# Six-layer cross network on 16384 rows of 4096 features

A Trainium2 kernel in raw Bass, and a series of changes to it. Each change is traced through the code, then its result is given.

Each layer's output equals the input row times a per-row scale plus a running sum of `b`, so the kernel computes six dot products per row, a short `tensor_tensor_scan` for the scale, and one multiply-add with `c_last`. The sync engine loads 128-row tiles into eight slots of `tiles`. Per batch of two tiles, the vector engine transposes chunks into `blocks`, the tensor engine forms `dots` and `turned`, the scalar engine makes `spread` and `growth`, and the vector engine scans and finishes the tiles, which the scalar queue stores. Setup borrows slots 7, 6 and 5 as `w_stage`, `b_stage` and `cw_prod`, and fills the PSUM buffer `scratch` five times to obtain `c_last` and `cw`. Semaphore counts order the engines, the slot reuse and the buffer reuse.

## The reference

~~~python
import numpy as np
import jax
import jax.numpy as jnp
def _softmax(x, axis=-1):
    return jax.nn.softmax(x, axis=axis)
def _gelu(x):
    return jax.nn.gelu(x, approximate=True)
def _silu(x):
    return jax.nn.silu(x)
def _sigmoid(x):
    return jax.nn.sigmoid(x)
def _layernorm(x, axis=-1, eps=1e-5):
    m = jnp.mean(x, axis=axis, keepdims=True)
    v = jnp.var(x, axis=axis, keepdims=True)
    return (x - m) / jnp.sqrt(v + eps)
def _scatter_add(tgt, idx, src, axis=0):
    return tgt.at[idx].add(src)
def _segment_sum(src, seg, n):
    return jax.ops.segment_sum(src, seg, n)
kernel_name = 'mk_rec_standalone_d1_rec_5a872a'
def setup_inputs(seed: int = 0):
    np.random.seed(seed)
    _w = jnp.asarray
    def _rec_inputs():
        import jax
        import jax.numpy as jnp
        _rk = jax.random.key(seed)
        r_inputs = -7.10856e-05 + 0.999911 * jax.random.normal(jax.random.fold_in(_rk, 1), (16384, 4096), jnp.float32)
        return r_inputs
    r_inputs = _rec_inputs()
    def _L0_rec_setup():
        import jax, jax.numpy as jnp
        import numpy as np
        B, D, L = (16384, 4096, 6)
        key = jax.random.key(seed)
        k_x, k_w = jax.random.split(key)
        inputs = jax.random.normal(k_x, (B, D), dtype=jnp.float32)
        bound = float(np.sqrt(6.0 / (D + 1)))
        w = jax.random.uniform(k_w, (L, D, 1), dtype=jnp.float32, minval=-bound, maxval=bound)
        b = jnp.zeros((L, D), dtype=jnp.float32)
        return {'inputs': inputs, 'w': w, 'b': b}
    _L0_rec_all = _L0_rec_setup()
    _L0_rec_in = {k: v for k, v in _L0_rec_all.items() if k in ('w', 'b', )}
    del _L0_rec_all
    return {
        "r_inputs": r_inputs,
        "L0_rec_w": _L0_rec_in["w"],
        "L0_rec_b": _L0_rec_in["b"],
    }
def reference(r_inputs, L0_rec_w, L0_rec_b):
    import jax
    import jax.numpy as jnp
    def _L0_rec_ref(inputs, w, b):
        import jax, jax.numpy as jnp
        import numpy as np
        B, D, L = (16384, 4096, 6)
        x0 = inputs
        def step(x, wb):
            wi, bi = wb
            xw = jnp.matmul(x, wi)
            x_new = x0 * xw + bi + x
            return (x_new, None)
        x, _ = jax.lax.scan(step, inputs, (w, b))
        return x
    y = _L0_rec_ref(r_inputs, L0_rec_w, L0_rec_b)
    return y
_drawn_inputs = setup_inputs
def setup_inputs(seed=0):
    import zlib
    import numpy as np
    out = dict(_drawn_inputs(seed))
    spreads = {'L0_rec_b': (0.0, 0.1)}
    factors = {}
    for name, (base, spread) in spreads.items():
        noise = np.random.default_rng([zlib.crc32(name.encode()), seed]).standard_normal(out[name].shape)
        drawn = base * np.exp(spread * noise) if base else spread * noise
        out[name] = jnp.asarray(drawn.astype(out[name].dtype))
    for name, factor in factors.items():
        out[name] = (out[name] * factor).astype(out[name].dtype)
    return out
~~~

## The kernel

This version passes the check below.

~~~python
from contextlib import ExitStack
import concourse.bass as bass
from concourse import mybir
F32 = mybir.dt.float32
ALU = mybir.AluOpType
ACT = mybir.ActivationFunctionType
P = 128
Q = 32
G = P // Q
TB = 2
BR = 4
KM = 2
NCHUNK = 4
LP = 8
BANK = 512
HALF_BANKS = 4
def cross_network(nc, x, w, b, out):
    rows, D = x.shape
    L = w.shape[0]
    n_tiles = rows // P
    n_batches = n_tiles // TB
    n_slots = BR * TB
    n_rounds = n_batches // BR
    CH = D // NCHUNK
    KB = CH // Q
    HALF = HALF_BANKS * BANK
    n_halves = D // HALF
    assert L <= LP and G * LP == Q and n_tiles % n_slots == 0 and D % HALF == 0 and CH % (Q * G) == 0
    w_rows = w.rearrange("l d a -> l (d a)")
    with ExitStack() as ctx:
        def sb(name, shape):
            return ctx.enter_context(nc.sbuf_tensor(name, shape, F32))
        def ps(name, shape):
            return ctx.enter_context(nc.psum_tensor(name, shape, F32))
        def sem(name):
            return ctx.enter_context(nc.semaphore(name))
        tiles = sb("tiles", [P, n_slots, D])
        blocks = sb("blocks", [P, NCHUNK, TB, CH])
        weights = sb("weights", [P, D // Q, Q])
        c_last = sb("c_last", [P, D])
        ones = sb("ones", [P, P])
        earlier = sb("earlier", [L, LP])
        ident = sb("ident", [L, LP])
        group_mask = sb("group_mask", [P, G])
        lanes = sb("lanes", [P, P // LP])
        layer_sel = sb("layer_sel", [P, KM, LP])
        cw_part = sb("cw_part", [L, n_halves])
        cw_sum = sb("cw_sum", [L, 1])
        cw_diag = sb("cw_diag", [L, LP])
        cw = sb("cw", [P, LP])
        spread = sb("spread", [P, TB, KM, G, Q])
        growth = sb("growth", [P, TB, LP])
        scale = sb("scale", [P, 2, TB, LP])
        w_stage = tiles[:, n_slots - 1, :]
        b_stage = tiles[0:L, n_slots - 2, :]
        cw_prod = tiles[0:L, n_slots - 3, :]
        dots = ps("dots", [P, TB, KM, Q])
        turned = ps("turned", [P, TB, LP])
        scratch = ps("scratch", [P, HALF])
        x_landed = [sem(f"x_landed{s}") for s in range(n_slots)]
        y_stored = [sem(f"y_stored{s}") for s in range(n_slots)]
        w_landed = [sem(f"w_landed{g}") for g in range(G)]
        b_landed = sem("b_landed")
        stage_zeroed = sem("stage_zeroed")
        ones_ready = sem("ones_ready")
        zeros_ready = sem("zeros_ready")
        masks_built = sem("masks_built")
        weights_ready = sem("weights_ready")
        group_mask_ready = sem("group_mask_ready")
        scratch_filled = sem("scratch_filled")
        products_summed = sem("products_summed")
        cw_summed = sem("cw_summed")
        cw_diag_ready = sem("cw_diag_ready")
        scratch_copied = sem("scratch_copied")
        blocks_ready = sem("blocks_ready")
        blocks_used = sem("blocks_used")
        dots_spread = sem("dots_spread")
        turned_ready = sem("turned_ready")
        growth_ready = sem("growth_ready")
        scale_ready = sem("scale_ready")
        tiles_done = sem("tiles_done")
        block = ctx.enter_context(nc.Block())
        @block.sync
        def _(sp):
            sp.dma_start(b_stage, b).then_inc(b_landed, 16)
            sp.dma_start(tiles[:, 0, :], x[0:P, :]).then_inc(x_landed[0], 16)
            sp.wait_ge(stage_zeroed, 2)
            for g in range(G):
                at = g * Q + g * LP
                sp.dma_start(w_stage[at:at + L, :], w_rows).then_inc(w_landed[g], 16)
            for s in range(1, n_slots):
                if s == n_slots - 3:
                    sp.wait_ge(products_summed, n_halves)
                    sp.wait_ge(weights_ready, 1)
                sp.dma_start(tiles[:, s, :], x[s * P:(s + 1) * P, :]).then_inc(x_landed[s], 16)
            with sp.Fori(1, n_rounds) as r:
                for s in range(n_slots):
                    sp.wait_ge(y_stored[s], r * 16)
                    sp.dma_start(tiles[:, s, :], x[bass.ds((r * n_slots + s) * P, P), :]).then_inc(x_landed[s], 16)
        @block.gpsimd
        def _(pool):
            nc.gpsimd.memset(w_stage[:, 0:D // 2], 0.0).then_inc(stage_zeroed, 1)
            nc.gpsimd.memset(layer_sel[:], 0.0).then_inc(zeros_ready, 1)
            nc.gpsimd.memset(ident[:], 0.0).then_inc(zeros_ready, 1)
            pool.wait_ge(ones_ready, 1)
            nc.gpsimd.affine_select(out=earlier[:], in_=ones[0:L, 0:LP], compare_op=ALU.is_ge, fill=0.0,
                                    base=-1, pattern=[[1, LP]], channel_multiplier=-1).then_inc(masks_built, 1)
            pool.wait_ge(zeros_ready, 2)
            nc.gpsimd.affine_select(out=ident[:], in_=ident[:], compare_op=ALU.not_equal, fill=1.0,
                                    base=0, pattern=[[-1, LP]], channel_multiplier=1).then_inc(masks_built, 1)
            for q in range(P // LP):
                m = q // G % KM
                nc.gpsimd.affine_select(out=layer_sel[:, m, :], in_=layer_sel[:, m, :],
                                        compare_op=ALU.not_equal, fill=1.0,
                                        base=-q * LP, pattern=[[-1, LP]],
                                        channel_multiplier=1).then_inc(masks_built, 1)
                pool.wait_ge(masks_built, 3 + q)
            nc.gpsimd.affine_select(out=lanes[:], in_=ones[:, 0:P // LP], compare_op=ALU.is_ge, fill=0.0,
                                    base=0, pattern=[[-LP, P // LP]],
                                    channel_multiplier=1).then_inc(masks_built, 1)
            pool.wait_ge(masks_built, 3 + P // LP)
            nc.gpsimd.affine_select(out=lanes[:], in_=lanes[:], compare_op=ALU.is_ge, fill=0.0,
                                    base=LP - 1, pattern=[[LP, P // LP]],
                                    channel_multiplier=-1).then_inc(masks_built, 1)
        @block.scalar
        def _(act):
            for h in range(n_halves):
                act.wait_ge(scratch_filled, h + 1)
                nc.scalar.copy(c_last[:, h * HALF:(h + 1) * HALF], scratch[:]).then_inc(scratch_copied, 1)
            act.wait_ge(scratch_filled, 2 * n_halves + 1)
            nc.scalar.copy(cw[:], scratch[:, 0:LP]).then_inc(scratch_copied, 1)
            def make_growth(batch, first=False):
                act.wait_ge(blocks_used, (batch + 1) * NCHUNK)
                if first:
                    act.wait_ge(group_mask_ready, 1)
                for g in range(G):
                    nc.scalar.activation(spread[:, :, :, g, :], dots[:], ACT.Copy,
                                         scale=group_mask[:, g:g + 1]).then_inc(dots_spread, 1)
                act.wait_ge(turned_ready, batch + 1)
                if not first:
                    act.wait_ge(scale_ready, batch * TB)
                nc.scalar.activation(growth[:], turned[:], ACT.Identity,
                                     bias=ones[:, 0:1]).then_inc(growth_ready, 1)
            def store(batch, round_, q):
                for t in range(TB):
                    s = q * TB + t
                    act.wait_ge(tiles_done, batch * TB + t + 1)
                    act.dma_start(out[bass.ds((round_ * n_slots + s) * P, P), :],
                                  tiles[:, s, :]).then_inc(y_stored[s], 16)
            make_growth(0, first=True)
            for q in range(1, BR):
                store(q - 1, 0, q - 1)
                make_growth(q)
            with act.Fori(1, n_rounds) as r:
                store(r * BR - 1, r - 1, BR - 1)
                make_growth(r * BR)
                for q in range(1, BR):
                    store(r * BR + q - 1, r, q - 1)
                    make_growth(r * BR + q)
            store(n_batches - 1, n_rounds - 1, BR - 1)
            for s in range(n_slots):
                act.wait_ge(y_stored[s], 16 * n_rounds)
        @block.vector
        def _(dve):
            nc.vector.memset(w_stage[:, D // 2:D], 0.0).then_inc(stage_zeroed, 1)
            nc.vector.memset(ones[:], 1.0).then_inc(ones_ready, 1)
            for g in range(G):
                dve.wait_ge(w_landed[g], 16)
            dve.wait_ge(stage_zeroed, 2)
            nc.vector.transpose(weights[:].rearrange("p k q -> p (k q)"), w_stage).then_inc(weights_ready, 1)
            for t in range(TB):
                dve.wait_ge(x_landed[t], 16)
                for c in range(NCHUNK):
                    last = nc.vector.transpose(blocks[:, c, t, :], tiles[:, t, c * CH:(c + 1) * CH])
                    if t == TB - 1:
                        last.then_inc(blocks_ready, 1)
            for h in range(n_halves):
                dve.wait_ge(scratch_filled, n_halves + h + 1)
                at = slice(h * HALF, (h + 1) * HALF)
                nc.vector.tensor_tensor_reduce(out=cw_prod[:, at], in0=scratch[0:L, :], in1=w_stage[0:L, at],
                                               scale=1.0, scalar=0.0, op0=ALU.mult, op1=ALU.add,
                                               accum_out=cw_part[:, h:h + 1]).then_inc(products_summed, 1)
            dve.wait_ge(products_summed, n_halves)
            nc.vector.reduce_sum(cw_sum[:], cw_part[:], mybir.AxisListType.X).then_inc(cw_summed, 1)
            dve.wait_ge(cw_summed, 1)
            dve.wait_ge(masks_built, 4 + P // LP)
            nc.vector.tensor_scalar(cw_diag[:], ident[:], cw_sum[:, 0:1], None, ALU.mult).then_inc(cw_diag_ready, 1)
            nc.vector.reduce_sum(group_mask[:], lanes[:].rearrange("p (i g) -> p g i", g=G),
                                 mybir.AxisListType.X).then_inc(group_mask_ready, 1)
            def transpose_chunk(batch, q, c):
                nc.vector.transpose(blocks[:, c, :, :].rearrange("p t n -> p (t n)"),
                                    tiles[:, q * TB:(q + 1) * TB, c * CH:(c + 1) * CH]
                                    ).then_inc(blocks_ready, 1)
            def scan(batch, q):
                dve.wait_ge(growth_ready, batch + 1)
                for t in range(TB):
                    nc.vector.tensor_tensor_scan(scale[:, q % 2, t, 0:L], growth[:, t, 0:L], cw[:, 0:L],
                                                 1.0, ALU.mult, ALU.add).then_inc(scale_ready, 1)
            def finish(batch, q, t):
                s = q * TB + t
                dve.wait_ge(scale_ready, batch * TB + t + 1)
                nc.vector.scalar_tensor_tensor(out=tiles[:, s, :], in0=tiles[:, s, :],
                                               scalar=scale[:, q % 2, t, L - 1:L], in1=c_last[:],
                                               op0=ALU.mult, op1=ALU.add).then_inc(tiles_done, 1)
            def transpose_and_finish(batch, q, landed):
                for s in range(q * TB, (q + 1) * TB):
                    dve.wait_ge(x_landed[s], landed)
                for c in range(NCHUNK):
                    dve.wait_ge(blocks_used, (batch - 1) * NCHUNK + c + 1)
                    transpose_chunk(batch, q, c)
                    if c == 1:
                        scan(batch - 1, (q - 1) % BR)
                    if c % 2 == 1:
                        finish(batch - 1, (q - 1) % BR, c // 2)
            dve.wait_ge(scratch_copied, n_halves + 1)
            for q in range(1, BR):
                transpose_and_finish(q, q, 16)
            with dve.Fori(1, n_rounds) as r:
                for q in range(BR):
                    transpose_and_finish(r * BR + q, q, r * 16 + 16)
            scan(n_batches - 1, BR - 1)
            for t in range(TB):
                finish(n_batches - 1, BR - 1, t)
        @block.tensor
        def _(pe):
            pe.wait_ge(b_landed, 16)
            pe.wait_ge(ones_ready, 1)
            pe.wait_ge(masks_built, 2)
            for h in range(2 * n_halves):
                if 1 <= h <= n_halves:
                    pe.wait_ge(scratch_copied, h)
                if h > n_halves:
                    pe.wait_ge(products_summed, h - n_halves)
                for c in range(HALF_BANKS):
                    at = (h % n_halves) * HALF + c * BANK
                    into = scratch[:, c * BANK:(c + 1) * BANK]
                    if h >= n_halves:
                        last = nc.tensor.matmul(into[0:L, :], earlier[:, 0:L], b_stage[:, at:at + BANK],
                                                start=True, stop=True)
                    else:
                        last = nc.tensor.matmul(into, ones[0:L, :], b_stage[:, at:at + BANK],
                                                start=True, stop=True)
                last.then_inc(scratch_filled, 1)
            pe.wait_ge(cw_diag_ready, 1)
            nc.tensor.matmul(scratch[:, 0:LP], ones[0:L, :], cw_diag[:], start=True,
                             stop=True).then_inc(scratch_filled, 1)
            pe.wait_ge(weights_ready, 1)
            parts = G // KM
            def batch_dots(batch, first=False):
                if not first:
                    pe.wait_ge(dots_spread, batch * G)
                for c in range(NCHUNK):
                    pe.wait_ge(blocks_ready, batch * NCHUNK + c + 1)
                    for k in range(0, KB, KM):
                        i = k // KM % parts
                        at = i * KM * Q
                        last = nc.tensor.matmul(dots[at:at + KM * Q, :, :, :],
                                                weights[:, c * KB + k:c * KB + k + KM, :],
                                                blocks[:, c, :, k * Q:(k + KM) * Q],
                                                start=(c == 0 and k < parts * KM),
                                                stop=(c == NCHUNK - 1 and k >= KB - parts * KM),
                                                tile_position=(0, at))
                    last.then_inc(blocks_used, 1)
                pe.wait_ge(dots_spread, batch * G + G)
                if not first:
                    pe.wait_ge(growth_ready, batch)
                else:
                    pe.wait_ge(masks_built, 4 + P // LP)
                for t in range(TB):
                    for m in range(KM):
                        last = nc.tensor.matmul(turned[:, t, :], spread[:, t, m, :, :], layer_sel[:, m, :],
                                                start=(m == 0), stop=(m == KM - 1))
                last.then_inc(turned_ready, 1)
            batch_dots(0, first=True)
            with pe.Fori(1, n_batches) as n:
                batch_dots(n)
_INS = ["r_inputs", "L0_rec_w", "L0_rec_b"]
def kernel(**inputs):
    import numpy as _np
    import concourse.bacc as _bacc
    from concourse import mybir as _mybir
    from concourse.bass_utils import run_bass_kernel_spmd as _run
    nc = _bacc.Bacc("TRN2", target_bir_lowering=False, num_devices=1)
    arrays, args = {}, []
    for name in _INS:
        a = _np.ascontiguousarray(inputs[name])
        arrays[f"in_{name}_dram"] = a
        args.append(nc.dram_tensor(f"in_{name}_dram", a.shape, _mybir.dt.from_np(a.dtype), kind="ExternalInput").ap())
    shape = tuple(arrays["in_r_inputs_dram"].shape)
    out = nc.dram_tensor("out_0_dram", shape, _mybir.dt.float32, kind="ExternalOutput").ap()
    cross_network(nc, *args, out)
    r = _run(nc, [arrays], core_ids=[0])
    return r.results[0]["out_0_dram"]
~~~

## The check

Each version is built for the chip and then run in the instruction-level simulator with its race detector on. The run must end, and the outputs must be finite and agree with the reference within bounds. A version can fail by a data race (a PSUM bank conflict among them), a semaphore race, a deadlock, NaN or inf, wrong values, a read of memory that it has not written, or a refusal by the build. The simulator fills memory that was never written with NaN and refuses most reads of bytes that still belong to an earlier tile.

## Change 1, to the kernel above

~~~diff
--- before.py
+++ after.py
@@ -82,15 +82,10 @@
         block = ctx.enter_context(nc.Block())
         @block.sync
         def _(sp):
-            sp.dma_start(b_stage, b).then_inc(b_landed, 16)
-            sp.dma_start(tiles[:, 0, :], x[0:P, :]).then_inc(x_landed[0], 16)
-            sp.wait_ge(stage_zeroed, 2)
-            for g in range(G):
-                at = g * Q + g * LP
-                sp.dma_start(w_stage[at:at + L, :], w_rows).then_inc(w_landed[g], 16)
-            for s in range(1, n_slots):
+            for s in range(n_slots):
                 if s == n_slots - 3:
                     sp.wait_ge(products_summed, n_halves)
+                    sp.wait_ge(scratch_filled, 2 * n_halves)
                     sp.wait_ge(weights_ready, 1)
                 sp.dma_start(tiles[:, s, :], x[s * P:(s + 1) * P, :]).then_inc(x_landed[s], 16)
             with sp.Fori(1, n_rounds) as r:
@@ -124,8 +119,13 @@
                                     channel_multiplier=-1).then_inc(masks_built, 1)
         @block.scalar
         def _(act):
+            act.dma_start(b_stage, b).then_inc(b_landed, 16)
+            act.wait_ge(stage_zeroed, 2)
+            for g in range(G):
+                at = g * Q + g * LP
+                act.dma_start(w_stage[at:at + L, :], w_rows).then_inc(w_landed[g], 16)
             for h in range(n_halves):
-                act.wait_ge(scratch_filled, h + 1)
+                act.wait_ge(scratch_filled, n_halves + h + 1)
                 nc.scalar.copy(c_last[:, h * HALF:(h + 1) * HALF], scratch[:]).then_inc(scratch_copied, 1)
             act.wait_ge(scratch_filled, 2 * n_halves + 1)
             nc.scalar.copy(cw[:], scratch[:, 0:LP]).then_inc(scratch_copied, 1)
@@ -168,14 +168,8 @@
                 dve.wait_ge(w_landed[g], 16)
             dve.wait_ge(stage_zeroed, 2)
             nc.vector.transpose(weights[:].rearrange("p k q -> p (k q)"), w_stage).then_inc(weights_ready, 1)
-            for t in range(TB):
-                dve.wait_ge(x_landed[t], 16)
-                for c in range(NCHUNK):
-                    last = nc.vector.transpose(blocks[:, c, t, :], tiles[:, t, c * CH:(c + 1) * CH])
-                    if t == TB - 1:
-                        last.then_inc(blocks_ready, 1)
             for h in range(n_halves):
-                dve.wait_ge(scratch_filled, n_halves + h + 1)
+                dve.wait_ge(scratch_filled, h + 1)
                 at = slice(h * HALF, (h + 1) * HALF)
                 nc.vector.tensor_tensor_reduce(out=cw_prod[:, at], in0=scratch[0:L, :], in1=w_stage[0:L, at],
                                                scale=1.0, scalar=0.0, op0=ALU.mult, op1=ALU.add,
@@ -212,6 +206,12 @@
                         scan(batch - 1, (q - 1) % BR)
                     if c % 2 == 1:
                         finish(batch - 1, (q - 1) % BR, c // 2)
+            for t in range(TB):
+                dve.wait_ge(x_landed[t], 16)
+                for c in range(NCHUNK):
+                    last = nc.vector.transpose(blocks[:, c, t, :], tiles[:, t, c * CH:(c + 1) * CH])
+                    if t == TB - 1:
+                        last.then_inc(blocks_ready, 1)
             dve.wait_ge(scratch_copied, n_halves + 1)
             for q in range(1, BR):
                 transpose_and_finish(q, q, 16)
@@ -227,20 +227,21 @@
             pe.wait_ge(ones_ready, 1)
             pe.wait_ge(masks_built, 2)
             for h in range(2 * n_halves):
-                if 1 <= h <= n_halves:
-                    pe.wait_ge(scratch_copied, h)
+                if h >= 1 and h <= n_halves:
+                    pe.wait_ge(products_summed, h)
                 if h > n_halves:
-                    pe.wait_ge(products_summed, h - n_halves)
+                    pe.wait_ge(scratch_copied, h - n_halves)
                 for c in range(HALF_BANKS):
                     at = (h % n_halves) * HALF + c * BANK
                     into = scratch[:, c * BANK:(c + 1) * BANK]
-                    if h >= n_halves:
+                    if h < n_halves:
                         last = nc.tensor.matmul(into[0:L, :], earlier[:, 0:L], b_stage[:, at:at + BANK],
                                                 start=True, stop=True)
                     else:
                         last = nc.tensor.matmul(into, ones[0:L, :], b_stage[:, at:at + BANK],
                                                 start=True, stop=True)
                 last.then_inc(scratch_filled, 1)
+            pe.wait_ge(scratch_copied, n_halves)
             pe.wait_ge(cw_diag_ready, 1)
             nc.tensor.matmul(scratch[:, 0:LP], ones[0:L, :], cw_diag[:], start=True,
                              stop=True).then_inc(scratch_filled, 1)
~~~

The change issues the `b_stage` and `w_stage` loads from the scalar queue, runs the `earlier` pass through `scratch` before the `ones` pass, and moves the first `blocks` transposes after the product setup. Two things are to be checked: whether each refill of `scratch` waits for the reader of its previous contents, and whether slots holding `b_stage`, `w_stage` and `cw_prod` are reloaded only after their last use.

`n_halves` is 2, so `scratch` is filled for h = 0 to 3 and once more from `cw_diag`. Fills 0 and 1 are now the `earlier` pass, read by `tensor_tensor_reduce` after `scratch_filled` 1 and 2. Fills 2 and 3 are the `ones` pass, read by the scalar copies after 3 and 4. The tensor engine waits for `products_summed` 1 before h = 1 and 2 before h = 2, for `scratch_copied` 1 before h = 3, and for `scratch_copied` 2 before the `cw_diag` matmul. Every refill follows the reader of the contents it replaces, in all four banks.

The sync engine issues slots 0 to 4 freely and at s = 5 waits for `products_summed` 2, `scratch_filled` 4 and `weights_ready` 1. Only the four fills read `b_stage`; only the transpose and the two products read `w_stage`; only the products write `cw_prod`. Those counts end all three uses before slots 5 to 7 are loaded.

The moved `blocks` transposes need only slots 0 and 1, which load without a wait, so no circle arises.

Verdict: it passes the check.

Result: the version passed the check.

## Change 2, to the kernel above

~~~diff
--- before.py
+++ after.py
@@ -89,7 +89,7 @@
                 at = g * Q + g * LP
                 sp.dma_start(w_stage[at:at + L, :], w_rows).then_inc(w_landed[g], 16)
             for s in range(1, n_slots):
-                if s == n_slots - 3:
+                if s == n_slots - 2:
                     sp.wait_ge(products_summed, n_halves)
                     sp.wait_ge(weights_ready, 1)
                 sp.dma_start(tiles[:, s, :], x[s * P:(s + 1) * P, :]).then_inc(x_landed[s], 16)
@@ -177,7 +177,7 @@
             for h in range(n_halves):
                 dve.wait_ge(scratch_filled, n_halves + h + 1)
                 at = slice(h * HALF, (h + 1) * HALF)
-                nc.vector.tensor_tensor_reduce(out=cw_prod[:, at], in0=scratch[0:L, :], in1=w_stage[0:L, at],
+                nc.vector.tensor_tensor_reduce(out=w_stage[0:L, at], in0=scratch[0:L, :], in1=w_stage[0:L, at],
                                                scale=1.0, scalar=0.0, op0=ALU.mult, op1=ALU.add,
                                                accum_out=cw_part[:, h:h + 1]).then_inc(products_summed, 1)
             dve.wait_ge(products_summed, n_halves)
~~~

The change writes the `tensor_tensor_reduce` product over `w_stage[0:L, at]` instead of `cw_prod` and moves the sync engine's wait from slot `n_slots - 3` to `n_slots - 2`. Two things are to be checked: whether the transpose into `weights` is ordered to finish reading `w_stage` before the product overwrites it, and whether slot `n_slots - 3` has no setup use left when its load is issued.

The vector engine issues the transpose that reads all of `w_stage` with `.then_inc(weights_ready, 1)`, then eight `blocks` transposes, then the first product, which now writes `w_stage[0:L, 0:2048]`. Between the two it waits for `x_landed[0]`, `x_landed[1]` and `scratch_filled` 3. The first two loads are issued before the sync engine waits for `weights_ready`. `scratch_filled` 3 rests on `b_landed`, `ones_ready`, `masks_built` and `scratch_copied`; the tensor engine's own `weights_ready` wait stands after the `cw_diag` matmul. No wait therefore carries the transpose's completion to the product, and its write to `tiles` is unordered against that read.

Slot 5 has lost its setup use, because no instruction names `cw_prod` any more. Its load may land at any time, and slots 6 and 7 still follow `products_summed` 2 and `weights_ready` 1.

The VectorE queue is a strict FIFO and eight transposes stand between, so a chip would have read the rows by then. The broken rule is the race detector's: program order on the vector engine is no synchronisation, and this is a data race.

Verdict: it fails with a data race.

Result: the version failed with a data race.

~~~text
RaceCondition: Single-core race (core 0)
WRITE(tiles) without proper synchronization with prior op READ(tiles) which is DVE instruction #3, but this WRITE is only synchronized with DVE instructions through #2.
Prior Instruction I-477 : DVE StreamTranspose wait:S[stage_zeroed]>=2 out=[dt.float32@weights_set:[[4096, 128], [1, 4096]]] in=[dt.float32@tiles_set+28672:[[32768, 128], [1, 4096]]]  update:S[weights_ready]++1
Current Instruction I-489 : DVE TENSOR_TENSOR_REDUCE wait:S[scratch_filled]>=3 out=[dt.float32@tiles_set+28672:[[32768, 6], [1, 2048]], dt.float32@cw_part_set:[[2, 6], [1, 1]]] in=[dt.float32@scratch_set:[[2048, 6], [1, 2048]], dt.float32@tiles_set+28672:[[32768, 6], [1, 2048]], 0, 1] isa_opcode=174 verify=True op_name=TENSOR_TENSOR_REDUCE rd1_en=True subdim=0 shape=CustomDveShape.TTSS imm2=0.0 row=1 perf_max=0 stateful=False 
~~~

## Change 3, to the kernel above

~~~diff
--- before.py
+++ after.py
@@ -53,7 +53,6 @@
         scale = sb("scale", [P, 2, TB, LP])
         w_stage = tiles[:, n_slots - 1, :]
         b_stage = tiles[0:L, n_slots - 2, :]
-        cw_prod = tiles[0:L, n_slots - 3, :]
         dots = ps("dots", [P, TB, KM, Q])
         turned = ps("turned", [P, TB, LP])
         scratch = ps("scratch", [P, HALF])
@@ -89,7 +88,7 @@
                 at = g * Q + g * LP
                 sp.dma_start(w_stage[at:at + L, :], w_rows).then_inc(w_landed[g], 16)
             for s in range(1, n_slots):
-                if s == n_slots - 3:
+                if s == n_slots - 2:
                     sp.wait_ge(products_summed, n_halves)
                     sp.wait_ge(weights_ready, 1)
                 sp.dma_start(tiles[:, s, :], x[s * P:(s + 1) * P, :]).then_inc(x_landed[s], 16)
@@ -174,10 +173,11 @@
                     last = nc.vector.transpose(blocks[:, c, t, :], tiles[:, t, c * CH:(c + 1) * CH])
                     if t == TB - 1:
                         last.then_inc(blocks_ready, 1)
+            dve.wait_ge(weights_ready, 1)
             for h in range(n_halves):
                 dve.wait_ge(scratch_filled, n_halves + h + 1)
                 at = slice(h * HALF, (h + 1) * HALF)
-                nc.vector.tensor_tensor_reduce(out=cw_prod[:, at], in0=scratch[0:L, :], in1=w_stage[0:L, at],
+                nc.vector.tensor_tensor_reduce(out=w_stage[0:L, at], in0=scratch[0:L, :], in1=w_stage[0:L, at],
                                                scale=1.0, scalar=0.0, op0=ALU.mult, op1=ALU.add,
                                                accum_out=cw_part[:, h:h + 1]).then_inc(products_summed, 1)
             dve.wait_ge(products_summed, n_halves)
@@ -208,19 +208,20 @@
                 for c in range(NCHUNK):
                     dve.wait_ge(blocks_used, (batch - 1) * NCHUNK + c + 1)
                     transpose_chunk(batch, q, c)
-                    if c == 1:
-                        scan(batch - 1, (q - 1) % BR)
-                    if c % 2 == 1:
-                        finish(batch - 1, (q - 1) % BR, c // 2)
+                finish(batch - 1, (q - 1) % BR, TB - 1)
+                scan(batch, q)
+                for t in range(TB - 1):
+                    finish(batch, q, t)
             dve.wait_ge(scratch_copied, n_halves + 1)
+            scan(0, 0)
+            for t in range(TB - 1):
+                finish(0, 0, t)
             for q in range(1, BR):
                 transpose_and_finish(q, q, 16)
             with dve.Fori(1, n_rounds) as r:
                 for q in range(BR):
                     transpose_and_finish(r * BR + q, q, r * 16 + 16)
-            scan(n_batches - 1, BR - 1)
-            for t in range(TB):
-                finish(n_batches - 1, BR - 1, t)
+            finish(n_batches - 1, BR - 1, TB - 1)
         @block.tensor
         def _(pe):
             pe.wait_ge(b_landed, 16)
~~~

The change writes the product over `w_stage` behind a `weights_ready` wait, drops `cw_prod`, moves the load guard one slot, and runs each batch's `scan` and first `finish` right after its own transposes. Two things are to be checked: whether the `growth_ready`, `tiles_done` and `blocks_used` waits form no cycle, and whether every batch gets one `scan` and one `finish` per tile, in `tiles_done` order.

For batch B the vector engine issues four `transpose_chunk` calls, `finish` of tile 1 of B-1, `scan` of B, then `finish` of tile 0 of B. The chunks wait for `blocks_used` 4(B-1)+c+1, from dots over chunks written one call earlier, or in setup for B = 1; their `x_landed` loads wait only for setup and for stores up to batch B-4. The scan waits for `growth_ready` B+1. `make_growth(B)` needs `blocks_used` 4B+4, fed by the chunks just written, and `scale_ready` 2B, from the preceding scan; it follows `store(B-1)`, which waits for `tiles_done` 2B. That increment is the `finish` placed ahead of the scan, so no circle closes.

Batch 0's scan and first `finish` precede the calls, calls 1 to 63 each add `finish`, `scan`, `finish`, and the closing line finishes tile 1 of batch 63. That is 64 scans and 128 finishes, tile t of B being increment 2B+t+1, the count `store` awaits.

The `growth_ready` chain also lies behind `blocks_ready` 4B+4 and `tiles_done` 2B, so neither the tile nor the `scale` half is overwritten early. The product waits for `weights_ready`, and slot 5 carries no setup data.

Verdict: it passes the check.

Result: the version passed the check.

## Change 4, to the kernel above

~~~diff
--- before.py
+++ after.py
@@ -53,7 +53,6 @@
         scale = sb("scale", [P, 2, TB, LP])
         w_stage = tiles[:, n_slots - 1, :]
         b_stage = tiles[0:L, n_slots - 2, :]
-        cw_prod = tiles[0:L, n_slots - 3, :]
         dots = ps("dots", [P, TB, KM, Q])
         turned = ps("turned", [P, TB, LP])
         scratch = ps("scratch", [P, HALF])
@@ -89,7 +88,7 @@
                 at = g * Q + g * LP
                 sp.dma_start(w_stage[at:at + L, :], w_rows).then_inc(w_landed[g], 16)
             for s in range(1, n_slots):
-                if s == n_slots - 3:
+                if s == n_slots - 2:
                     sp.wait_ge(products_summed, n_halves)
                     sp.wait_ge(weights_ready, 1)
                 sp.dma_start(tiles[:, s, :], x[s * P:(s + 1) * P, :]).then_inc(x_landed[s], 16)
@@ -174,10 +173,11 @@
                     last = nc.vector.transpose(blocks[:, c, t, :], tiles[:, t, c * CH:(c + 1) * CH])
                     if t == TB - 1:
                         last.then_inc(blocks_ready, 1)
+            dve.wait_ge(weights_ready, 1)
             for h in range(n_halves):
                 dve.wait_ge(scratch_filled, n_halves + h + 1)
                 at = slice(h * HALF, (h + 1) * HALF)
-                nc.vector.tensor_tensor_reduce(out=cw_prod[:, at], in0=scratch[0:L, :], in1=w_stage[0:L, at],
+                nc.vector.tensor_tensor_reduce(out=w_stage[0:L, at], in0=scratch[0:L, :], in1=w_stage[0:L, at],
                                                scale=1.0, scalar=0.0, op0=ALU.mult, op1=ALU.add,
                                                accum_out=cw_part[:, h:h + 1]).then_inc(products_summed, 1)
             dve.wait_ge(products_summed, n_halves)
~~~

The change writes the product over `w_stage[0:L, at]` after a new `weights_ready` wait, removes `cw_prod`, and moves the sync engine's guard to slot `n_slots - 2`. Two things are to be checked: whether slot `n_slots - 3` is free of setup data when its unguarded load lands, and whether every read of the original `w_stage` rows is complete before the product replaces them.

Setup places `b_stage` in slot 6 and `w_stage` in slot 7. The product's output is now `w_stage[0:L, at]`, and the name `cw_prod` is gone from both its definition and its only use. No setup instruction reads or writes slot 5, so its load at s = 5 meets nothing. At s = 6 the sync engine waits for `products_summed` 2 and `weights_ready` 1. The products read `scratch` after `scratch_filled` 3 and 4, so `products_summed` 2 also follows the fourth fill, the last reader of `b_stage`.

Two kinds of instruction read the original `w_stage`: the transpose into `weights`, over 128 partitions and 4096 columns, and the products. The transpose increments `weights_ready`, and the vector engine waits for 1 before the product loop, so that read has completed. Product h = 0 reads and replaces columns 0 to 2047 in one instruction with the same pattern; product h = 1 uses columns 2048 to 4095, which the first leaves alone.

The wait is on an increment from an instruction ahead of it in the same queue, and that transpose needs only `w_landed` and `stage_zeroed`.

Verdict: it passes the check.

Result: the version passed the check.

## Change 5, on top of change 3

~~~diff
--- before.py
+++ after.py
@@ -88,7 +88,7 @@
                 at = g * Q + g * LP
                 sp.dma_start(w_stage[at:at + L, :], w_rows).then_inc(w_landed[g], 16)
             for s in range(1, n_slots):
-                if s == n_slots - 2:
+                if s == n_slots - 3:
                     sp.wait_ge(products_summed, n_halves)
                     sp.wait_ge(weights_ready, 1)
                 sp.dma_start(tiles[:, s, :], x[s * P:(s + 1) * P, :]).then_inc(x_landed[s], 16)
~~~

The change moves the sync engine's waits on `products_summed` and `weights_ready` from before the load of slot `n_slots - 2` to before that of slot `n_slots - 3`. Two things are to be checked: whether those two semaphores can reach their counts with only the slots below `n_slots - 3` loaded, and whether the loads over `b_stage` and `w_stage` still follow the waits.

With the guard at s = 5, the sync engine has issued `b_stage`, the four `w_stage` loads and slots 0 to 4 before it waits. The transpose behind `weights_ready` needs `w_landed` and `stage_zeroed` 2, the latter from two memsets that wait for nothing. The products need `x_landed[0]` and `x_landed[1]` for the `blocks` transposes ahead of them, `weights_ready` 1, and `scratch_filled` 3 and 4. Those fills need `b_landed`, `ones_ready`, `masks_built` 2, `scratch_copied` 1 and 2 from scalar copies of fills 1 and 2, and `products_summed` 1. None of them depends on the load of an `x` tile into slot 5, 6 or 7, so `products_summed` reaches 2 and the guard opens.

Slots 6 and 7 are issued after s = 5 by the same sync program, hence after both waits. The second product follows the fourth fill, so `products_summed` 2 covers every matmul that reads `b_stage`; together with `weights_ready` 1 it covers the transpose and both products on `w_stage`.

Slot 5, whose load now waits as well, has no setup use in the version this starts from. Its load is merely later, and `x_landed[5]` still orders the first transpose of it.

Verdict: it passes the check.

Result: the version passed the check.

## Change 6, to the kernel above

~~~diff
--- before.py
+++ after.py
@@ -89,7 +89,7 @@
                 at = g * Q + g * LP
                 sp.dma_start(w_stage[at:at + L, :], w_rows).then_inc(w_landed[g], 16)
             for s in range(1, n_slots):
-                if s == n_slots - 3:
+                if s == n_slots - 2:
                     sp.wait_ge(products_summed, n_halves)
                     sp.wait_ge(weights_ready, 1)
                 sp.dma_start(tiles[:, s, :], x[s * P:(s + 1) * P, :]).then_inc(x_landed[s], 16)
~~~

The change moves the sync engine's waits on `products_summed` and `weights_ready` so that they precede the load of slot `n_slots - 2` instead of slot `n_slots - 3`. Two things are to be checked: whether the loads over `b_stage` and `w_stage` follow the last reads of those views, and whether the load of slot `n_slots - 3` is ordered against the writes to `cw_prod`.

Slots 6 and 7 hold `b_stage` and `w_stage`, and their loads come at s = 6 and s = 7, behind the moved waits. The products run after `scratch_filled` 3 and 4, so `products_summed` 2 follows the last matmul that reads `b_stage`; with `weights_ready` 1 it also covers the transpose and both products that read `w_stage`. Those two loads are ordered.

`cw_prod` is `tiles[0:L, n_slots - 3, :]`, rows 0 to 5 of slot 5. The sync engine now issues s = 5 with no wait, writing all 128 partitions of that slot and raising `x_landed[5]`. The first `tensor_tensor_reduce` writes `cw_prod[:, 0:2048]` after waits on `w_landed`, `stage_zeroed`, `x_landed[0]`, `x_landed[1]` and `scratch_filled` 3. The vector engine first waits for `x_landed[5]` in `transpose_and_finish(2, 2, 16)`, long after.

Two writes to the same bytes of `tiles` therefore have no order in either direction. If the product lands second, rows 640 to 645 of `x` are replaced by products of `b` and `w`, on a chip as well: a data race.

Verdict: it fails with a data race.

Result: the version failed with a data race.

~~~text
RaceCondition: Single-core race (core 0)
WRITE(tiles) without proper synchronization with prior op WRITE(tiles) that updates x_landed5 to 16, but this WRITE only waited on x_landed5 >= 0. The prior op is SDMA packets on HWDGE queue of SP (qSPDynamicHW) engines 0,1,2,3,4,5,6,7,8,9,10,11,12,13,14,15 (#10 on engine 0).
Prior Instruction I-63 :  SP DMACopy out=[dt.float32@tiles_set+20480:[[32768, 128], [1, 4096]]] in=[dt.float32@in_r_inputs_dram_set+2621440:[[4096, 128], [1, 4096]]] queue=qSPDynamicHW mode=Copy oob_is_err=True cce_op=AluOpType.bypass single_packet=False ant_dge_precooked=True  update:S[x_landed5]+=16
[cut]
~~~

## Change 7, to the kernel above

~~~diff
--- before.py
+++ after.py
@@ -174,10 +174,11 @@
                     last = nc.vector.transpose(blocks[:, c, t, :], tiles[:, t, c * CH:(c + 1) * CH])
                     if t == TB - 1:
                         last.then_inc(blocks_ready, 1)
+            dve.wait_ge(weights_ready, 1)
             for h in range(n_halves):
                 dve.wait_ge(scratch_filled, n_halves + h + 1)
                 at = slice(h * HALF, (h + 1) * HALF)
-                nc.vector.tensor_tensor_reduce(out=cw_prod[:, at], in0=scratch[0:L, :], in1=w_stage[0:L, at],
+                nc.vector.tensor_tensor_reduce(out=w_stage[0:L, at], in0=scratch[0:L, :], in1=w_stage[0:L, at],
                                                scale=1.0, scalar=0.0, op0=ALU.mult, op1=ALU.add,
                                                accum_out=cw_part[:, h:h + 1]).then_inc(products_summed, 1)
             dve.wait_ge(products_summed, n_halves)
~~~

The change adds a vector-engine wait on `weights_ready` and directs the elementwise output of `tensor_tensor_reduce` to `w_stage[0:L, at]` instead of `cw_prod`. Two things are to be checked: whether the transpose into `weights` has finished reading `w_stage` before the first product is written, and whether each half's product leaves intact the `w_stage` columns that the other half still has to read.

The transpose into `weights` reads all of `w_stage` and carries `.then_inc(weights_ready, 1)`. The new `dve.wait_ge(weights_ready, 1)` stands on the same engine, after the `blocks` transposes and ahead of the product loop. The increment fires when the transpose completes, so its read is over before any product is written. The wait cannot block for good, since the transpose is earlier in the queue and needs only `w_landed` and `stage_zeroed`.

`HALF` is 2048, so h = 0 works on columns 0 to 2047 and h = 1 on columns 2048 to 4095. Output and `in1` are the same slice, `w_stage[0:L, at]`, so each instruction replaces elements it alone still reads, and the other half's columns are untouched. The sums leave through `accum_out` into separate columns of `cw_part`, and nothing later reads the products themselves.

The sync engine's guard remains at s = 5 and waits for `products_summed` 2 and `weights_ready` 1. The load over slot 7 therefore comes after both product writes, and the load over `b_stage` after the four fills those products depend on.

Verdict: it passes the check.

Result: the version passed the check.

## Change 8, on top of change 3

~~~diff
--- before.py
+++ after.py
@@ -221,7 +221,9 @@
             with dve.Fori(1, n_rounds) as r:
                 for q in range(BR):
                     transpose_and_finish(r * BR + q, q, r * 16 + 16)
-            finish(n_batches - 1, BR - 1, TB - 1)
+            scan(n_batches - 1, BR - 1)
+            for t in range(TB):
+                finish(n_batches - 1, BR - 1, t)
         @block.tensor
         def _(pe):
             pe.wait_ge(b_landed, 16)
~~~

The change replaces the closing `finish` of tile `TB - 1` with a `scan` of the last batch and a `finish` of each of its `TB` tiles. Two things are to be checked: whether each tile of the last batch is scaled and shifted exactly once over the whole program, and whether the `tiles_done` counts that `store` awaits are reached only when the awaited tile is final.

In the version this starts from, `transpose_and_finish(63, 3, ...)` already ends with `scan(63, 3)` and `finish(63, 3, 0)`; only tile 1 of the last batch is left open. The new closing lines scan batch 63 again, finish tile 0 a second time, then finish tile 1. The second scan writes `scale[:, 1, 0, 0:6]`, and the first `finish(63, 3, 0)` reads element 5 of that row. The scan waits only for `growth_ready` 64, reached before the first scan; behind it lies `store(62)` with `tiles_done` 126, while that `finish` is increment 127. No wait covers it, so the write to `scale` races with that read on the same engine.

`store` awaits 127 for tile 0 and 128 for tile 1. Increment 127 releases slot 6 while the repeated `finish` rewrites it, and that repeat supplies 128, releasing slot 7 unfinished. Tile 0 is scaled and shifted twice.

The scan stands ahead of these in vector order, so its race is met first. It rewrites equal numbers from an unchanged `growth`; the repeated `finish` is what would harm a chip's output.

Verdict: it fails with a data race.

Result: the version failed with a data race.

~~~text
RaceCondition: Single-core race (core 0)
WRITE(scale) without proper synchronization with prior op READ(scale) which is DVE instruction #525, but this WRITE is only synchronized with DVE instructions through #523.
Prior Instruction I-710 : DVE TensorScalarPtr wait:S[scale_ready]>=R[DVE_tmp_707] out=[dt.float32@tiles_set+24576:[[32768, 128], [1, 4096]]] in=[dt.float32@tiles_set+24576:[[32768, 128], [1, 4096]], dt.float32@scale_set+21:[[32, 128], [1, 1]], dt.float32@c_last_set:[[4096, 128], [1, 4096]]] op0=AluOpType.mult reverse0=False op1=AluOpType.add reverse1=False apply_transpose=False is_tensor_scalar_addr=False is_scalar_tensor_tensor=True is_tensor_tensor_scan=False negate_second_output=False  update:S[tiles_done]++1
[cut]
~~~
